# Tail of the last batch's output stage: half of the product made token-major, partial sums turned by vector transposes and DMA

A Trainium2 kernel in Tile, reviewed for correctness before it was run.

## The reference

~~~python
import numpy as np
import jax
import jax.numpy as jnp
def _softmax(x, axis=-1):
    return jax.nn.softmax(x, axis=axis)
def _gelu(x):
    return jax.nn.gelu(x, approximate=True)
def _silu(x):
    return jax.nn.silu(x)
def _sigmoid(x):
    return jax.nn.sigmoid(x)
def _layernorm(x, axis=-1, eps=1e-05):
    m = jnp.mean(x, axis=axis, keepdims=True)
    v = jnp.var(x, axis=axis, keepdims=True)
    return (x - m) / jnp.sqrt(v + eps)
def _scatter_add(tgt, idx, src, axis=0):
    return tgt.at[idx].add(src)
def _segment_sum(src, seg, n):
    return jax.ops.segment_sum(src, seg, n)
kernel_name = 'mk_prb_d1_jaxref_r4_2f3741'
def setup_inputs(seed: int=0):
    np.random.seed(seed)
    _w = jnp.asarray
    def _L0_attn_setup():
        import jax, jax.numpy as jnp
        import numpy as np
        B, N, C, H = (8, 1024, 256, 16)
        D = C // H
        EPS = 1e-12
        def _l2norm(x):
            n = jnp.sqrt(jnp.sum(x * x, axis=-1, keepdims=True))
            return x / jnp.maximum(n, EPS)
        key = jax.random.key(seed)
        ks = jax.random.split(key, 5)
        return {'x': jax.random.normal(ks[0], (B, N, C), dtype=jnp.float32), 'qkv_w': jax.random.normal(ks[1], (C, 3 * C), dtype=jnp.float32) * 0.02, 'qkv_b': jax.random.normal(ks[2], (3 * C,), dtype=jnp.float32) * 0.02, 'proj_w': jax.random.normal(ks[3], (C, C), dtype=jnp.float32) * 0.02, 'proj_b': jax.random.normal(ks[4], (C,), dtype=jnp.float32) * 0.02}
    _L0_attn_in = _L0_attn_setup()
    def _L0_ffn_setup():
        import jax, jax.numpy as jnp
        import numpy as np
        HIDDEN = 256
        INTER = 1024
        key = jax.random.key(seed)
        k1, k2, k3, k4, k5 = jax.random.split(key, 5)
        hidden_states = jax.random.normal(k1, (4, 512, HIDDEN), dtype=jnp.float32)
        W1 = jax.random.normal(k2, (HIDDEN, INTER), dtype=jnp.float32) * (1.0 / np.sqrt(HIDDEN))
        b1 = jax.random.normal(k3, (INTER,), dtype=jnp.float32) * 0.02
        W2 = jax.random.normal(k4, (INTER, HIDDEN), dtype=jnp.float32) * (1.0 / np.sqrt(INTER))
        b2 = jax.random.normal(k5, (HIDDEN,), dtype=jnp.float32) * 0.02
        return {'hidden_states': hidden_states, 'W1': W1, 'b1': b1, 'W2': W2, 'b2': b2}
    _L0_ffn_in = _L0_ffn_setup()
    _d = {'L0_attn_x': _L0_attn_in['x'], 'L0_attn_qkv_w': _L0_attn_in['qkv_w'], 'L0_attn_qkv_b': _L0_attn_in['qkv_b'], 'L0_attn_proj_w': _L0_attn_in['proj_w'], 'L0_attn_proj_b': _L0_attn_in['proj_b'], 'L0_ffn_W1': _L0_ffn_in['W1'], 'L0_ffn_b1': _L0_ffn_in['b1'], 'L0_ffn_W2': _L0_ffn_in['W2'], 'L0_ffn_b2': _L0_ffn_in['b2']}
    _x0 = _d['L0_attn_x']
    _d['L0_attn_x'] = jax.random.normal(jax.random.fold_in(jax.random.key(seed), 1), (8, 1024, 256), dtype=_x0.dtype)
    del _x0
    return _d
def reference(L0_attn_x, L0_attn_qkv_w, L0_attn_qkv_b, L0_attn_proj_w, L0_attn_proj_b, L0_ffn_W1, L0_ffn_b1, L0_ffn_W2, L0_ffn_b2):
    def _L0_attn_ref(x, qkv_w, qkv_b, proj_w, proj_b):
        import jax, jax.numpy as jnp
        import numpy as np
        B, N, C, H = (8, 1024, 256, 16)
        D = C // H
        EPS = 1e-12
        def _l2norm(x):
            n = jnp.sqrt(jnp.sum(x * x, axis=-1, keepdims=True))
            return x / jnp.maximum(n, EPS)
        b, n, c = x.shape
        qkv = (x @ qkv_w + qkv_b).reshape(b, n, 3, H, D)
        qkv = jnp.transpose(qkv, (2, 0, 3, 1, 4))
        q, k, v = (qkv[0], qkv[1], qkv[2])
        q = _l2norm(q)
        k = _l2norm(k)
        kv = jnp.einsum('bhnd,bhne->bhde', k, v)
        out = jnp.einsum('bhnd,bhde->bhne', q, kv)
        out = jnp.transpose(out, (0, 2, 1, 3)).reshape(b, n, c)
        return out @ proj_w + proj_b
    def _L0_ffn_ref(hidden_states, W1, b1, W2, b2):
        import jax, jax.numpy as jnp
        import numpy as np
        HIDDEN = 256
        INTER = 1024
        h = jax.nn.relu(jnp.einsum('bsh,hi->bsi', hidden_states, W1) + b1)
        return jnp.einsum('bsi,ih->bsh', h, W2) + b2
    x = L0_attn_x
    xn = _layernorm(x, axis=-1)
    x = x + _L0_attn_ref(xn, L0_attn_qkv_w, L0_attn_qkv_b, L0_attn_proj_w, L0_attn_proj_b) + _L0_ffn_ref(xn, L0_ffn_W1, L0_ffn_b1, L0_ffn_W2, L0_ffn_b2)
    return x
_drawn_inputs = setup_inputs
def setup_inputs(seed=0):
    import zlib
    import numpy as np
    out = dict(_drawn_inputs(seed))
    spreads = {}
    factors = {'L0_attn_proj_b': 6.418, 'L0_ffn_b1': 8.0, 'L0_ffn_b2': 6.418}
    for name, (base, spread) in spreads.items():
        noise = np.random.default_rng([zlib.crc32(name.encode()), seed]).standard_normal(out[name].shape)
        drawn = base * np.exp(spread * noise) if base else spread * noise
        out[name] = jnp.asarray(drawn.astype(out[name].dtype))
    for name, factor in factors.items():
        out[name] = (out[name] * factor).astype(out[name].dtype)
    return out
~~~

## The kernel before

This version passed the check below.

~~~python
from contextlib import ExitStack
import concourse.bass as bass
import concourse.tile as tile
from concourse import mybir
from concourse.bass import ts
from concourse.masks import make_identity
from concourse._compat import with_exitstack
F32 = mybir.dt.float32
AF = mybir.ActivationFunctionType
ALU = mybir.AluOpType
AX = mybir.AxisListType
@with_exitstack
def kernel_body(
    ctx: ExitStack,
    tc: tile.TileContext,
    x: bass.AP,
    qkv_w: bass.AP,
    qkv_b: bass.AP,
    proj_w: bass.AP,
    proj_b: bass.AP,
    w1: bass.AP,
    b1: bass.AP,
    w2: bass.AP,
    b2: bass.AP,
    out: bass.AP,
):
    nc = tc.nc
    P = 128
    B, N, C = x.shape
    H, D = 16, 16
    assert H * D == C
    INTER = w1.shape[1]
    NT = N // P
    HT = NT // 2
    HN = N // 2
    KC = C // P
    FC = INTER // P
    G = P // D
    S = 32
    R = P // S
    NP, HP = NT // 2, HT // 2
    WARM = 15
    LN_EPS = 1e-5
    L2_EPS = 1e-12
    const = ctx.enter_context(tc.tile_pool(name="const", bufs=1))
    big = ctx.enter_context(tc.tile_pool(name="big", bufs=2))
    one = ctx.enter_context(tc.tile_pool(name="one", bufs=1))
    work = ctx.enter_context(tc.tile_pool(name="work", bufs=2))
    small = ctx.enter_context(tc.tile_pool(name="small", bufs=2))
    psum = ctx.enter_context(tc.tile_pool(name="psum", bufs=7, space=bass.MemoryType.PSUM))
    ps_mix = ctx.enter_context(tc.tile_pool(name="ps_mix", bufs=1, space=bass.MemoryType.PSUM))
    CJ = C // R
    def rows_v(v, b, n):
        return v[b].rearrange("(n p t) c -> n p t c", n=2, p=P)[n]
    def squares_v(v, b, n, j):
        return v[b].rearrange("(n s r t) (j c) -> n j s r t c", n=2, s=S, r=R, j=R)[n, j]
    def bank(shape, name):
        return psum.tile(shape, F32, tag="bank", name=name)
    xs, xqs, xns, xnTs, xSs, hTs, qks, qTs, mixes, Ms, hSs = ({} for _ in range(11))
    def load(b, cuts=(0, HT, NT)):
        if b not in xs:
            xs[b] = xns[b] = one.tile([P, NT, C], F32, tag=f"x{b % 2}", name=f"x_{b}")
        for i, j in zip(cuts, cuts[1:]):
            n = i // HT
            nc.sync.dma_start(
                out=xs[b][:, i:j, :],
                in_=rows_v(x, min(b, B - 1), n)[:, i - n * HT : j - n * HT, :],
            )
    def load_squares(b, halves=(0, 1)):
        xqs[b] = one.tile([P, 2, R, HT, CJ], F32, tag="xq", name=f"xq_{b}")
        for n in halves:
            for j in range(R):
                nc.sync.dma_start(out=xqs[b][ts(j, S), n], in_=squares_v(x, b, n, j))
    ctx.enter_context(tc.manual_schedule())
    wqkv_sb = const.tile([P, KC, 3 * C], F32, tag="wqkv", name="wqkv_sb")
    qkvb_sb = const.tile([P, 3 * C], F32, tag="qkvb", name="qkvb_sb")
    def load_wqkv(cols, queue=nc.sync):
        for k in range(KC):
            queue.dma_start(out=wqkv_sb[:, k, cols], in_=qkv_w[ts(k, P), cols])
    def load_qkvb(cols):
        nc.sync.dma_start(out=qkvb_sb[:, cols], in_=qkv_b[cols].partition_broadcast(P))
    of_qk, of_v = slice(0, 2 * C), slice(2 * C, 3 * C)
    load(0, (0, 1, 2, 4))
    load_qkvb(of_qk)
    load(0, (4, 6, 8))
    w1_sb = const.tile([P, KC, INTER], F32, tag="w1", name="w1_sb")
    for k in reversed(range(KC)):
        nc.sync.dma_start(out=w1_sb[:, k, :], in_=w1[ts(k, P), :])
    load_wqkv(of_v)
    load_qkvb(of_v)
    projw_sb = const.tile([P, KC, C], F32, tag="projw", name="projw_sb")
    w2_sb = const.tile([P, FC, C], F32, tag="w2", name="w2_sb")
    ob = const.tile([P, 3, 2], F32, tag="ob", name="ob")
    def load_halves(dst, w):
        src = w.rearrange("(k p) (j m c) -> m j p k c", p=P, m=2, c=S)
        for m in range(2):
            for j in range(R):
                nc.sync.dma_start(out=dst[:, :, (m * R + j) * S : (m * R + j + 1) * S], in_=src[m, j])
    def load_rest():
        load_halves(w2_sb, w2)
        load_halves(projw_sb, proj_w)
        for i, v in enumerate((proj_b, b2)):
            for j in range(R):
                nc.sync.dma_start(
                    out=ob[ts(j, S), i, :],
                    in_=v.rearrange("(j m c) -> j c m", m=2, c=S)[j],
                )
    mean = one.tile([P, P], F32, tag="Mt", name="mean")
    nc.vector.memset(mean, 1.0 / P)
    ident = const.tile([P, P], F32, tag="ident", name="ident")
    make_identity(nc, ident)
    eps_sb = const.tile([P, 1], F32, tag="eps", name="eps_sb")
    nc.vector.memset(eps_sb, LN_EPS)
    root = const.tile([P, 1], F32, tag="root", name="root")
    nc.scalar.activation(root, eps_sb, AF.Sqrt)
    load_wqkv(of_qk, nc.scalar)
    ones = const.tile([P, 1], F32, tag="ones", name="ones")
    nc.vector.memset(ones, 1.0)
    blk = const.tile([P, G], F32, tag="blk", name="blk")
    nc.vector.tensor_reduce(blk, ident.rearrange("p (g d) -> p g d", d=D), AX.X, ALU.add)
    def sums_of_b(eng, blocks, t):
        b11, b12, b21, b22 = blocks
        for dst, p, q in (
            (t[0], b12, b11), (t[1], b22, t[0]), (b12, b22, b12), (t[2], b21, t[1]),
        ):
            eng.tensor_tensor(dst, p, q, ALU.subtract)
    def sums_of_a(eng, blocks, s1, s2, s4, s3=True):
        a11, a12, a21, a22 = blocks
        eng.tensor_tensor(s1, a21, a22, ALU.add)
        eng.tensor_tensor(s2, s1, a11, ALU.subtract)
        eng.tensor_tensor(s4, a12, s2, ALU.subtract)
        if s3:
            eng.tensor_tensor(a21, a11, a21, ALU.subtract)
    HM, FH, HC = INTER // 2, FC // 2, C // 2
    w1t = const.tile([P, 3, HM], F32, tag="w1t", name="w1t")
    w2t = const.tile([P, 3, FH, HC], F32, tag="w2t", name="w2t")
    def sums_of_w1():
        sums_of_b(
            nc.gpsimd, [w1_sb[:, k, ts(m, HM)] for k in range(2) for m in range(2)],
            [w1t[:, i, :] for i in range(3)],
        )
    def sums_of_w2():
        sums_of_b(
            nc.gpsimd, [w2_sb[:, ts(k, FH), ts(m, HC)] for k in range(2) for m in range(2)],
            [w2t[:, i, :, :] for i in range(3)],
        )
    def sum_of_biases():
        nc.gpsimd.tensor_tensor(ob[:, 2, :], ob[:, 0, :], ob[:, 1, :], ALU.add)
    def halves(tt):
        return [tt[:, k, ts(n, HP), :, :] for n in range(2) for k in range(2)]
    def sums_of_x(b, part):
        a11, a12, a21, a22 = halves(xnTs[b])
        if part == 0:
            xSs[b] = [
                one.tile([P, HP, P, 2], F32, tag=f"xS{i}", name=f"xS{i}_{b}") for i in (1, 2)
            ]
            s1, s2 = xSs[b]
            nc.gpsimd.tensor_tensor(s1, a21, a22, ALU.add)
            nc.gpsimd.tensor_tensor(s2, s1, a11, ALU.subtract)
            if b > 0:
                s3_of_x(b)
        else:
            s4 = one.tile([P, HP, P, 2], F32, tag="xS4", name=f"xS4_{b}")
            nc.gpsimd.tensor_tensor(s4, a12, xSs[b][1], ALU.subtract)
            xSs[b].append(s4)
    def s3_of_x(b):
        a11, a12, a21, a22 = halves(xnTs[b])
        nc.gpsimd.tensor_tensor(a21, a11, a21, ALU.subtract)
    stats = {}
    def norm_stats(b, tiles):
        for _ in norm_stats_steps(b, tiles):
            pass
    def norm_stats_steps(b, tiles):
        xt, n = xs[b], len(tiles)
        st = work.tile([P, NT, 6], F32, tag="st", name=f"st_{b}_{tiles[0]}")[:, :n, :]
        mv = small.tile([P, NT, 2], F32, tag="mv", name=f"mv_{b}_{tiles[0]}")[:, :n, :]
        for i, t in enumerate(tiles):
            nc.vector.bn_stats(st[:, i, :], xt[:, t, :])
            yield
        for i in range(n):
            nc.vector.bn_aggr(mv[:, i, :], st[:, i, :])
        rstd = small.tile([P, NT], F32, tag="rstd", name=f"rstd_{b}_{tiles[0]}")[:, :n]
        nc.scalar.activation(rstd, mv[:, :, 1], AF.Sqrt, bias=eps_sb)
        for i, t in enumerate(tiles):
            stats[b, t] = i, mv, rstd
        yield
    def norm_scale(b, tiles, on_act):
        i, mv, rstd = stats[b, tiles[0]]
        nc.vector.reciprocal(rstd, rstd)
        if on_act:
            nmr = small.tile([P, NT], F32, tag="nmr", name=f"nmr_{b}_{i}")[:, : len(tiles)]
            nc.vector.scalar_tensor_tensor(nmr, mv[:, :, 0], -1.0, rstd, ALU.mult, ALU.mult)
            for t in tiles:
                stats[b, t] += (nmr,)
    def norm_apply(b, tiles):
        for t in tiles:
            xt, xn = xs[b][:, t, :], xns[b][:, t, :]
            i, mv, rstd, *nmr = stats.pop((b, t))
            if nmr:
                nc.scalar.activation(
                    xn, xt, AF.Identity, bias=nmr[0][:, i : i + 1], scale=rstd[:, i : i + 1]
                )
            else:
                nc.vector.tensor_scalar(
                    xn, xt, mv[:, i, 0:1], rstd[:, i : i + 1], ALU.subtract, ALU.mult
                )
    def turn(dst, src, name):
        sq = one.tile([P, R, KC, NP, S, 2], F32, tag="turn", name=f"turn_{name}")
        src = src[:, :, 0:C].rearrange("p (u w) (k j s) -> p j k u w s", w=2, k=KC, s=S)
        for j in range(R):
            nc.vector.transpose(sq[:, j, :, :, :, :].rearrange("p k u s w -> p k u w s"), src[:, j])
            for r in range(R):
                nc.sync.dma_start(
                    out=dst[ts(j, S), :, :, ts(r, S), :], in_=sq[ts(r, S), j, :, :, :, :]
                )
            yield
    turns = {}
    def turn_x(b):
        if b not in xnTs:
            xnTs[b] = big.tile([P, KC, NP, P, 2], F32, tag="xnT", name=f"xnT_{b}")
            turns["x", b] = turn(xnTs[b], xns[b], f"x_{b}")
        next(turns["x", b])
    def project(b, within={}, behind={}, held_to=0):
        xnT = xnTs[b]
        if b not in qks:
            qks[b] = one.tile([P, NT, 2 * C], F32, tag="qk", name=f"qk_{b}")
        qk = qks[b]
        late, held, adds = [], [], []
        for h in range(2):
            ss = small.tile([P, HT, 2 * H], F32, tag="ssk" if h else "ssq", name=f"ss_{b}_{h}", bufs=1)
            for s in range(2):
                norms_of[b, h, s] = ss[:, :, ts(s, H)]
            for i in range(HT):
                t = h * HT + i
                pq = bank([P, 512], f"pq_{b}_{t}")
                for kc in range(KC):
                    nc.tensor.matmul(
                        pq, xnT[:, kc, t // 2, :, t % 2], wqkv_sb[:, kc, 0 : 2 * C],
                        start=(kc == 0), stop=(kc == KC - 1), skip_group_check=True,
                    )
                    if kc == 0:
                        within.get(t, lambda: None)()
                adds.append(
                    lambda t=t, pq=pq: nc.vector.tensor_tensor(
                        qk[:, t, :], pq, qkvb_sb[:, 0 : 2 * C], ALU.add
                    )
                )
                while adds and t > 0:
                    adds.pop(0)()
                def square(t=t, ss=ss, i=i):
                    sq = work.tile([P, 2 * C], F32, tag="yt", name=f"sq_{b}_{t}")
                    nc.scalar.activation(sq, qk[:, t, :], AF.Square)
                    return lambda: nc.vector.tensor_reduce(
                        ss[:, i, :], sq.rearrange("p (g d) -> p g d", d=D), AX.X, ALU.add
                    )
                held.append(square)
                while held and t >= held_to:
                    late.append(held.pop(0)())
                    while len(late) > 1:
                        late.pop(0)()
                behind.get(t, lambda: None)()
        while late:
            late.pop(0)()
    norms_of = {}
    def invert(ss):
        nc.vector.tensor_scalar_max(ss, ss, L2_EPS * L2_EPS)
        nc.scalar.activation(ss, ss, AF.Sqrt)
        nc.vector.reciprocal(ss, ss)
    def norms_of_first(s):
        parts = [norms_of[0, h, s] for h in range(2)]
        for p in parts:
            nc.vector.tensor_scalar_max(p, p, L2_EPS * L2_EPS)
        yield
        for p in parts:
            nc.scalar.activation(p, p, AF.Sqrt)
        yield
        for p in parts:
            nc.vector.reciprocal(p, p)
        yield
    wt = const.tile([P, 3, C], F32, tag="wt", name="wt")
    dbias = const.tile([P, C], F32, tag="dbias", name="dbias")
    def sums_of_wqk():
        nc.gpsimd.tensor_tensor(dbias, qkvb_sb[:, 0:C], qkvb_sb[:, C : 2 * C], ALU.subtract)
        sums_of_b(
            nc.gpsimd, [wqkv_sb[:, k, ts(m, C)] for k in range(2) for m in range(2)],
            [wt[:, i, :] for i in range(3)],
        )
    def part_of_qk(b, n, g, m):
        return qks[b][:, n * HT + 2 * g : n * HT + 2 * g + 2, ts(m, C)]
    def squares_of(b, n, g, m, ss):
        sq = work.tile([P, 2, C], F32, tag="yt", name=f"sq_{b}_{n}_{g}_{m}")
        nc.scalar.activation(sq, part_of_qk(b, n, g, m), AF.Square)
        return lambda: nc.vector.tensor_reduce(
            ss[:, n * HT + 2 * g : n * HT + 2 * g + 2, :],
            sq.rearrange("p w (g d) -> p w g d", d=D), AX.X, ALU.add,
        )
    def project_by_sums(b, within=()):
        xnT, xS = xnTs[b], xSs[b]
        ss = small.tile([P, NT, H], F32, tag="ssk", name=f"ssk_{b}", bufs=1)
        a11, a12, s3, a22 = halves(xnT)
        s1, s2, s4 = xS
        b11, t3, b21, b22 = (wqkv_sb[:, k, ts(m, C)] for k in range(2) for m in range(2))
        t1, t2, t4 = (wt[:, i, :] for i in range(3))
        bq, bk = (
            qkvb_sb[:, ts(m, C)].unsqueeze(1).to_broadcast([P, 2, C]) for m in range(2)
        )
        def mm(dst, a, rhs, g, start, stop):
            for w in range(2):
                nc.tensor.matmul(
                    dst[:, w, :], a[:, g, :, w], rhs, start=start and w == 0, stop=stop,
                    skip_group_check=True,
                )
        def add(dst, p, q):
            nc.vector.tensor_tensor(dst, p, q, ALU.add)
            return dst
        def tmp(name, g):
            pool = work if name == "u2" else one
            return pool.tile([P, 2, C], F32, tag=name, name=f"{name}_q_{b}_{g}")
        banks = []
        for g, order in enumerate(("cade", "aedc")):
            banks.append({s: bank([P, 2, C], f"pq{s}_{b}_{g}") for s in order})
        u2s, late = [], []
        for g in range(2):
            a, c_, d, e = (banks[g][s] for s in "acde")
            mm(a, a11, b11, g, True, False)
            u1 = add(tmp("u1", g), a, bk)
            for step in within[:1] if g == 0 else ():
                step()
            mm(e, s1, t1, g, True, False)
            mm(c_, s2, t2, g, True, True)
            u2 = add(tmp("u2", g), c_, u1)
            u2s.append(u2)
            mm(d, s3, t3, g, True, False)
            u3 = add(tmp("u3", g), d, u2)
            if g == 0:
                for step in within[1:]:
                    step()
                qks[b] = one.tile([P, NT, 2 * C], F32, tag="qk", name=f"qk_{b}")
            add(part_of_qk(b, 1, g, 1), e, u3)
            while late:
                late.pop(0)()
            late.append(squares_of(b, 1, g, 1, ss))
        for g in range(2):
            a, c_, d, e = (banks[g][s] for s in "acde")
            mm(a, a12, b21, g, False, True)
            add(part_of_qk(b, 0, g, 0), a, bq)
            mm(d, a22, t4, g, False, True)
            add(part_of_qk(b, 1, g, 0), d, u2s[g])
            mm(e, s4, b22, g, False, True)
            add(part_of_qk(b, 0, g, 1), e, u2s[g])
            while late:
                late.pop(0)()
            late.append(squares_of(b, 0, g, 1, ss))
        late.pop(0)()
        q1 = qks[b][:, HT:NT, 0:C]
        nc.gpsimd.tensor_tensor(
            q1, q1, dbias.unsqueeze(1).to_broadcast([P, HT, C]), ALU.add
        )
        invert(ss)
        for h in range(2):
            norms_of[b, h, 1] = ss[:, ts(h, HT), :]
            scale(nc.gpsimd, b, h, 1)
    def norms_of_q(b):
        ss = small.tile([P, NT, H], F32, tag="ssq", name=f"ssq_{b}", bufs=1)
        late = []
        for n in range(2):
            for g in range(2):
                late.append(squares_of(b, n, g, 0, ss))
                if len(late) == 2:
                    late.pop(0)()
        late.pop(0)()
        invert(ss)
        for h in range(2):
            norms_of[b, h, 0] = ss[:, ts(h, HT), :]
    def scale(eng, b, h, s):
        part = qks[b][:, ts(h, HT), ts(s, C)].rearrange("p t (g d) -> p t g d", d=D)
        eng.tensor_tensor(
            part, part,
            norms_of[b, h, s].unsqueeze(3).to_broadcast([P, HT, H, D]), ALU.mult,
        )
    def turn_q(b):
        if b not in qTs:
            qTs[b] = one.tile([P, KC, NP, P, 2], F32, tag="qT", name=f"qT_{b}")
            turns["q", b] = turn(qTs[b], qks[b], f"q_{b}")
        next(turns["q", b])
    def fold_bias_of_v():
        wv = wqkv_sb[:, :, of_v]
        of_rows = bank([P, C], "of_rows")
        nc.tensor.matmul(of_rows, mean, wv[:, 0, :], start=True, stop=True)
        yield
        a = one.tile([P, C], F32, tag="ksum", name="a")
        nc.vector.scalar_tensor_tensor(
            a, qkvb_sb[:, of_v], 1.0 / P, of_rows, ALU.mult, ALU.subtract
        )
        yield
        nc.vector.tensor_tensor(wv, wv, a.unsqueeze(1).to_broadcast([P, KC, C]), ALU.add)
        yield
    def shift(b):
        part = xns[b][:, :, 0:P]
        nc.scalar.activation(part, part, AF.Identity, bias=ones)
    def mix_g(b):
        qk, xn = qks[b], xns[b]
        gp = ps_mix.tile([P, KC, C], F32, tag="mix", name=f"gp_{b}")
        for f in range(KC):
            for t in range(NT):
                nc.tensor.matmul(
                    gp[:, f, :], xn[:, t, ts(f, P)], qk[:, t, C : 2 * C],
                    start=(t == 0), stop=(t == NT - 1),
                )
        gT = one.tile([P, KC, C], F32, tag="gT", name=f"gT_{b}")
        nc.scalar.copy(gT, gp)
        mixes[b] = gT
    gsums = {}
    def blocks_of_xn(b):
        return [xns[b][:, ts(n, HT), ts(f, P)] for f in range(KC) for n in range(2)]
    def blocks_of_kn(b):
        return [
            qks[b][:, ts(n, HT), C + f * P : C + (f + 1) * P] for n in range(2) for f in range(KC)
        ]
    def g_sums(b, part):
        a11, a12, a21, a22 = blocks_of_xn(b)
        b11, b12, b21, b22 = blocks_of_kn(b) if part else [None] * 4
        def tile_of(tag, name):
            return one.tile([P, HT, P], F32, tag=tag, name=f"g{name}_{b}")
        def sub(dst, p, q, op=ALU.subtract):
            nc.gpsimd.tensor_tensor(dst, p, q, op)
        if part == 0:
            s2 = tile_of("gs2", "s2")
            sub(a21, a11, a21)
            sub(s2, a22, a21)
            gsums[b] = [s2]
        elif part == 1:
            gs = one.tile([P, 4, HT, P], F32, tag="turn", name=f"gs_{b}")
            s1, s4, t1, t2 = (gs[:, i] for i in range(4))
            sub(t1, b12, b11)
            sub(s1, gsums[b][0], a11, ALU.add)
            sub(t2, b22, t1)
            sub(b12, b22, b12)
            gsums[b] += [s1, s4, t1, t2]
        else:
            s2, s1, s4, t1, t2 = gsums[b]
            t4 = tile_of("u1", "t4")
            sub(t4, b21, t2)
            sub(s4, a12, s2)
            gsums[b] = [s1, s2, s4, t1, t2, t4]
    def mix_g_by_sums(b):
        a11, a12, s3, a22 = blocks_of_xn(b)
        b11, t3, b21, b22 = blocks_of_kn(b)
        s1, s2, s4, t1, t2, t4 = gsums.pop(b)
        a = ps_mix.tile([P, P], F32, tag="mix", name=f"gpa_{b}")
        c_, d, e = (bank([P, P], f"gp{s}_{b}") for s in "cde")
        us = one.tile([P, 3, P], F32, tag="u3", name=f"u_g_{b}")
        def mm(dst, l, r, start, stop):
            for t in range(HT):
                nc.tensor.matmul(
                    dst, l[:, t, :], r[:, t, :], start=start and t == 0,
                    stop=stop and t == HT - 1, skip_group_check=True,
                )
        def add(dst, p, q):
            nc.vector.tensor_tensor(dst, p, q, ALU.add)
        mm(a, a11, b11, True, False)
        nc.scalar.copy(us[:, 0], a)
        mm(e, s1, t1, True, False)
        mm(c_, s2, t2, True, True)
        add(us[:, 1], c_, us[:, 0])
        mm(d, s3, t3, True, False)
        add(us[:, 2], d, us[:, 1])
        gT = one.tile([P, KC, C], F32, tag="gT", name=f"gT_{b}")
        add(gT[:, 1, P:C], e, us[:, 2])
        mm(a, a12, b21, False, True)
        nc.scalar.copy(gT[:, 0, 0:P], a)
        mm(d, a22, t4, False, True)
        add(gT[:, 1, 0:P], d, us[:, 1])
        mm(e, s4, b22, False, True)
        add(gT[:, 0, P:C], e, us[:, 1])
        mixes[b] = gT
    def mix_kv(b):
        gT = mixes.pop(b)
        kvp = ps_mix.tile([P, KC, P], F32, tag="mix", name=f"kvp_{b}")
        for c in range(KC):
            cols = slice(2 * C + c * P, 2 * C + (c + 1) * P)
            for f in range(KC):
                nc.tensor.matmul(
                    kvp[:, c, :], wqkv_sb[:, f, cols], gT[:, f, ts(c, P)],
                    start=(f == 0), stop=(f == KC - 1),
                )
        kvm = one.tile([P, KC, P], F32, tag="Mt", name=f"kvm_{b}")
        for c in range(KC):
            nc.vector.tensor_tensor(
                kvm[:, c, :].rearrange("p (g d) -> p g d", d=D),
                kvp[:, c, :].rearrange("p (g d) -> p g d", d=D),
                blk.unsqueeze(2).to_broadcast([P, G, D]), ALU.mult,
            )
        mixes[b] = kvm
    def mix_m(b):
        kvm = mixes.pop(b)
        mp = ps_mix.tile([P, KC, C], F32, tag="mix", name=f"mp_{b}")
        for c in range(KC):
            nc.tensor.matmul(mp[:, c, :], kvm[:, c, :], projw_sb[:, c, :], start=True, stop=True)
        M = one.tile([P, KC, C], F32, tag="M", name=f"M_{b}")
        Mt = one.tile([P, 3, HC], F32, tag="Mt", name=f"Mt_{b}")
        Ms[b] = M, Mt
        nc.vector.tensor_copy(M, mp)
        sums_of_b(
            nc.gpsimd, [M[:, k, ts(m, HC)] for k in range(2) for m in range(2)],
            [Mt[:, i, :] for i in range(3)],
        )
    def hidden(b):
        xnT, xS = xnTs[b], xSs[b]
        hT = one.tile([P, FC, NP, P, 2], F32, tag="hT", name=f"hT_{b}")
        hTs[b] = hT
        a11, a12, s3, a22 = halves(xnT)
        s1, s2, s4 = xS
        hSs[b] = hS = one.tile([P, 3, FH + 1, HP, P, 2], F32, tag="hS", name=f"hS_{b}")
        def mm(dst, lhsT, rhs, start, stop):
            nc.tensor.matmul(dst, lhsT, rhs, start=start, stop=stop, skip_group_check=True)
        def block(i, n, m):
            return hT[:, i + m * FH, ts(n, HP), :, :]
        def relu(i, n, m, src):
            fc = i + m * FH
            nc.scalar.activation(
                block(i, n, m), src, AF.Relu, bias=b1_sb[:, fc : fc + 1]
            )
        def add(dst, p, q):
            nc.vector.tensor_tensor(dst, p, q, ALU.add)
            return dst
        def tmp(name):
            pool = work if name[:2] == "u2" else one
            return pool.tile([P, HP, P, 2], F32, tag=name[:2], name=f"{name}_{b}")
        held = {}
        def first(i):
            a, c_, d = (bank([P, HP, P, 2], f"ph{s}_{b}_{i}") for s in "acd")
            lo = ts(i, P)
            mm(a, w1_sb[:, 0, lo], a11, True, False)
            u1 = tmp(f"u1_{i}")
            nc.scalar.copy(u1, a)
            mm(c_, w1t[:, 1, lo], s2, True, True)
            u2 = add(tmp(f"u2_{i}"), c_, u1)
            mm(d, w1_sb[:, 0, HM + i * P : HM + (i + 1) * P], s3, True, False)
            u3 = add(tmp(f"u3_{i}"), d, u2)
            held[i] = [a, d, u2, u3]
        def fifth(i):
            e = bank([P, HP, P, 2], f"phe_{b}_{i}")
            mm(e, w1t[:, 0, ts(i, P)], s1, True, False)
            relu(i, 1, 1, add(block(i, 1, 1), e, held[i].pop()))
            held[i].append(e)
        def last(i):
            a, d, u2, e = held.pop(i)
            lo = ts(i, P)
            mm(a, w1_sb[:, 1, lo], a12, False, True)
            relu(i, 0, 0, a)
            mm(d, w1t[:, 2, lo], a22, False, True)
            relu(i, 1, 0, add(block(i, 1, 0), d, u2))
            mm(e, w1_sb[:, 1, HM + i * P : HM + (i + 1) * P], s4, False, True)
            relu(i, 0, 1, add(block(i, 0, 1), e, u2))
        def sums_of_h(i):
            sums_of_a(
                nc.vector if b == B - 1 and i == FH - 1 else nc.gpsimd,
                [block(i, n, k) for n in range(2) for k in range(2)],
                *(hS[:, s, i] for s in range(3)),
            )
        by_sums = b < B - 1
        small_steps = first_steps(b) if b == 0 else later_steps(b)
        steps = [lambda: first(0), lambda: fifth(0)]
        for i in range(FH):
            if i + 1 < FH:
                steps += [lambda i=i: first(i + 1)]
            steps += [lambda i=i: last(i)]
            if i + 1 < FH:
                steps += [lambda i=i: fifth(i + 1)]
        of_h = {3: (0,), 6: (1,), 9: () if by_sums else (2,), 11: (2, 3) if by_sums else (3,)}
        for n, step in enumerate(steps):
            step()
            if by_sums and n == 10:
                sums_of_x(b + 1, 0)
            if by_sums and n == 11:
                sums_of_x(b + 1, 1)
            for i in of_h.get(n, ()):
                sums_of_h(i)
            for small in small_steps.get(n, ()):
                small()
    def first_steps(b):
        lo, hi, fold = range(HT), range(HT, NT), fold_bias_of_v()
        of_k, of_q = norms_of_first(1), norms_of_first(0)
        return {
            0: [lambda: load_squares(b), lambda: norm_apply(b + 1, lo)],
            1: [lambda: next(of_k)] * 3 + [lambda h=h: scale(nc.gpsimd, b, h, 1) for h in range(2)],
            2: [lambda: shift(b)],
            4: [
                lambda: norm_stats(b + 1, hi), lambda: norm_scale(b + 1, hi, True),
                lambda: norm_apply(b + 1, hi), lambda: next(of_q), lambda: next(of_q),
                lambda: next(of_q), lambda: mix_g(b), lambda: next(fold),
            ] + [lambda: turn_x(b + 1)] * R,
            5: [lambda: next(fold), lambda: next(fold), sums_of_wqk, sum_of_biases]
            + [lambda h=h: scale(nc.gpsimd, b, h, 0) for h in range(2)],
            6: [lambda: shift(b + 1)],
            7: [lambda: mix_kv(b)],
            8: [lambda: g_sums(b + 1, 0)],
            10: [lambda: mix_m(b), lambda: turn_q(b)],
            11: [lambda: turn_q(b), lambda: load(b + 2)],
        }
    def later_steps(b):
        return {
            0: [lambda: g_sums(b + 1, 0)] if b + 1 < B else [],
            1: [lambda: mix_kv(b)],
            2: [lambda: scale(nc.vector, b, 0, 0)],
            3: [lambda: scale(nc.vector, b, 1, 0)],
            4: [lambda: mix_m(b)],
            5: [lambda: turn_q(b)],
            6: [lambda: turn_q(b)],
            7: [lambda: turn_q(b)],
            8: [lambda: turn_q(b)],
            11: [lambda: sums_of_q(b)],
        }
    def sums_of_q(b):
        sums_of_a(
            nc.vector if b == B - 1 else nc.gpsimd,
            halves(qTs[b]), *(hSs[b][:, s, FH] for s in range(3)),
        )
    def product(dst, lhs, rhs, start, stop):
        for n, (l, r) in enumerate(zip(lhs, rhs)):
            nc.tensor.matmul(
                dst, l, r, start=start and n == 0, stop=stop and n == len(lhs) - 1,
                skip_group_check=True,
            )
    def second(b, early=lambda: None, between=lambda: None):
        xq, hT, hS, qT, (M, Mt) = xqs[b], hTs[b], hSs[b], qTs[b], Ms[b]
        a11, a12, s3, a22 = (
            [hT[:, i + k * FH, ts(n, HP), :, :] for i in range(FH)] + [qT[:, k, ts(n, HP), :, :]]
            for n in range(2) for k in range(2)
        )
        s1, s2, s4 = ([hS[:, s, i] for i in range(FH + 1)] for s in range(3))
        b11, t3, b21, b22 = (
            [w2_sb[:, i + k * FH, ts(m, HC)] for i in range(FH)] + [M[:, k, ts(m, HC)]]
            for k in range(2) for m in range(2)
        )
        t1, t2, t4 = ([w2t[:, s, i, :] for i in range(FH)] + [Mt[:, s, :]] for s in range(3))
        def tmp(name):
            pool = work if name in ("u2", "yt") else one
            return pool.tile([P, HP, P, 2], F32, tag=name, name=f"{name}_o_{b}")
        def add(dst, p, q):
            nc.vector.tensor_tensor(dst, p, q, ALU.add)
            return dst
        def turn_back(n, m, y):
            yt = tmp("yt").rearrange("p a b c -> p (a b c)").rearrange(
                "p (u w r c) -> p u w r c", w=2, r=R, c=S
            )
            nc.vector.transpose(
                yt.rearrange("p u w r c -> p u r w c"),
                y.rearrange("p u (s r) w -> p u r w s", r=R),
            )
            xh = xq[:, n, :, :, ts(m, S)].rearrange("p r t c -> p t r c")
            eng = nc.vector if b == B - 1 and m == 1 else nc.gpsimd
            eng.tensor_tensor(xh, xh, yt.rearrange("p u w r c -> p (u w) r c"), ALU.add)
        def join(n, m, bank_, u):
            y = tmp("y")
            nc.vector.scalar_tensor_tensor(y, bank_, ob[:, 2, m : m + 1], u, ALU.add, ALU.add)
            turn_back(n, m, y)
        def store(n):
            for j in range(R):
                queue = nc.scalar if b == B - 1 and j % 2 else nc.sync
                queue.dma_start(out=squares_v(out, b, n, j), in_=xq[ts(j, S), n])
        def back_on_pe(m, y, tiles, name):
            tp = bank([P, HT, R, S], f"tp{name}_{b}")
            for t in tiles:
                nc.tensor.transpose(
                    tp[:, t].rearrange("p j c -> p (j c)"), y[:, t // 2, :, t % 2], ident
                )
            xh = xs[B].rearrange("p (n t) (j m c) -> n m p t j c", n=2, m=2, c=S)[1, m]
            at = slice(tiles[0], tiles[-1] + 1)
            nc.vector.tensor_tensor(xh[:, at], xh[:, at], tp[:, at], ALU.add)
        a, c_, d, e = (bank([P, HP, P, 2], f"po{s}_{b}") for s in "acde")
        if b < B - 1:
            parts = [lambda r: r]
        else:
            parts = [lambda r: r[:, 0], lambda r: r[:, 1, :, 0], lambda r: r[:, 1, :, 1]]
        ds = [parts[0](d)] + [
            part(bank([P, HP, P, 2], f"po{s}_{b}")) for s, part in zip("fg", parts[1:])
        ]
        product(a, b11, a11, True, False)
        u1 = tmp("u1")
        nc.scalar.copy(u1, a)
        product(c_, t2, s2, True, True)
        u2 = add(tmp("u2"), c_, u1)
        early()
        u3 = tmp("u3")
        for du, part in zip(ds, parts):
            product(du, t3, [part(r) for r in s3], True, False)
            add(part(u3), du, part(u2))
        between()
        product(e, t1, s1, True, False)
        if b < B - 1:
            join(1, 1, e, u3)
        else:
            y22 = tmp("u1")
            nc.vector.scalar_tensor_tensor(y22, e, ob[:, 2, 1:2], u3, ALU.add, ALU.add)
        yield
        product(a, b21, a12, False, True)
        y = tmp("y")
        nc.scalar.activation(y, a, AF.Identity, bias=ob[:, 2, 0:1])
        turn_back(0, 0, y)
        product(e, b22, s4, False, True)
        join(0, 1, e, u2)
        store(0)
        if b < B - 1:
            product(d, t4, a22, False, True)
            join(1, 0, d, u2)
            store(1)
        else:
            back_on_pe(1, y22, range(HT), "o22")
            y21 = tmp("y")
            def last_store(t, n):
                (nc.sync if t + n == HT else nc.scalar).dma_start(
                    out=rows_v(out, b, 1)[:, t : t + n, :], in_=xs[B][:, HT + t : HT + t + n, :]
                )
            for k in range(len(ds) + 1):
                if k < len(ds):
                    part = parts[k]
                    product(ds[k], t4, [part(r) for r in a22], False, True)
                    nc.vector.scalar_tensor_tensor(
                        part(y21), ds[k], ob[:, 2, 0:1], part(u2), ALU.add, ALU.add
                    )
                if k == 1:
                    back_on_pe(0, y21, (0, 1), "o21_0")
                    last_store(0, 2)
                elif k > 1:
                    back_on_pe(0, y21, (k,), f"o21_{k}")
                    last_store(k, 1)
        yield
    warm = bank([P, HT, P], "warm")
    nc.tensor.matmul(warm[:, 0, :], mean, mean, start=True, stop=True)
    def keep_warm(n):
        for i in range(n):
            nc.tensor.transpose(warm[:, i % HT, :], ident, ident)
    keep_warm(WARM)
    xnTs[0] = big.tile([P, KC, NP, P, 2], F32, tag="xnT", name="xnT_0")
    def turn_tile(t):
        tp = bank([P, KC, P], f"tpx_{t}")
        for kc in range(KC):
            nc.tensor.transpose(tp[:, kc, :], xns[0][:, t, ts(kc, P)], ident)
        nc.scalar.copy(xnTs[0][:, :, t // 2, :, t % 2], tp)
    def scale_and_apply(t):
        norm_scale(0, (t,), False)
        norm_apply(0, (t,))
    norm_stats(0, (0,))
    norm_scale(0, (0,), False)
    i, mv, rstd = stats.pop((0, 0))
    for kc in range(KC):
        part = xs[0][:, 0, ts(kc, P)]
        nc.vector.tensor_scalar(part, part, mv[:, i, 0:1], rstd[:, i : i + 1], ALU.subtract, ALU.mult)
    norm_stats_1 = norm_stats_steps(0, (1,))
    for kc in range(KC):
        tp = bank([P, P], f"tpx_0_{kc}")
        nc.tensor.transpose(tp, xns[0][:, 0, ts(kc, P)], ident)
        nc.scalar.copy(xnTs[0][:, kc, 0, :, 0], tp)
        for _ in norm_stats_1:
            pass
    keep_warm(2)
    scale_and_apply(1)
    norm_stats(0, (2,))
    sums_of_w1()
    def tile_1():
        turn_tile(1)
        norm_stats(0, (3,))
        scale_and_apply(2)
        scale_and_apply(3)
    b1_sb = const.tile([P, FC], F32, tag="b1", name="b1_sb")
    def tiles_2_3():
        norm_stats(0, (4, 5))
        for t in (2, 3):
            turn_tile(t)
        norm_stats(0, (6, 7))
        for pair in ((4, 5), (6, 7)):
            norm_scale(0, pair, False)
            norm_apply(0, pair)
    def tiles_4_to_7():
        for t in range(HT, NT):
            turn_tile(t)
        sums_of_x(0, 0)
        sums_of_x(0, 1)
    load(1)
    nc.sync.dma_start(out=b1_sb, in_=b1.rearrange("(k p) -> p k", p=P))
    of_next = norm_stats_steps(1, range(HT))
    project(
        0, {0: tile_1, 1: tiles_2_3, 3: tiles_4_to_7},
        {t: lambda n=n: [next(of_next) for _ in range(n)] for t, n in ((3, 1), (4, 1), (5, 1), (6, 2))}
        | {7: lambda: norm_scale(1, range(HT), True)},
        3,
    )
    load_rest()
    s3_of_x(0)
    sums_of_w2()
    for b in range(B):
        if b > 0:
            load_squares(b, (0,) if b == B - 1 else (0, 1))
            if b + 2 < B:
                load(b + 2)
            if b == B - 1:
                load(B, (HT, NT))
        hidden(b)
        if b == 0:
            def last_turn():
                turn_q(0)
                sums_of_q(0)
            project_by_sums(1, [lambda: turn_q(0), last_turn])
        elif b + 1 < B:
            project_by_sums(b + 1)
        if b + 1 < B:
            g_sums(b + 1, 1)
            def early():
                if b + 2 < B:
                    norm_stats(b + 2, range(NT))
                    norm_scale(b + 2, range(NT), True)
            out_parts = second(b, early, lambda: g_sums(b + 1, 2))
        else:
            out_parts = second(b)
        next(out_parts)
        if b + 1 < B:
            mix_g_by_sums(b + 1)
        if b + 2 < B:
            norm_apply(b + 2, range(NT))
            for _ in range(R):
                turn_x(b + 2)
        if b + 1 < B:
            norms_of_q(b + 1)
        next(out_parts)
        if b + 2 < B:
            shift(b + 2)
_INS = [
    "L0_attn_x", "L0_attn_qkv_w", "L0_attn_qkv_b", "L0_attn_proj_w", "L0_attn_proj_b",
    "L0_ffn_W1", "L0_ffn_b1", "L0_ffn_W2", "L0_ffn_b2",
]
_OUTS = [((8, 1024, 256), "float32")]
def kernel(**inputs):
    import numpy as _np
    import concourse.bacc as _bacc
    import concourse.tile as _tile
    from concourse import mybir as _mybir
    from concourse.bass_utils import run_bass_kernel_spmd as _run
    nc = _bacc.Bacc("TRN2", target_bir_lowering=False, num_devices=1)
    arrays, args = {}, []
    for name in _INS:
        a = _np.ascontiguousarray(inputs[name])
        arrays[f"in_{name}_dram"] = a
        args.append(nc.dram_tensor(f"in_{name}_dram", a.shape, _mybir.dt.from_np(a.dtype), kind="ExternalInput").ap())
    for i, (shape, dtype) in enumerate(_OUTS):
        dt = _mybir.dt.from_np(_np.dtype(dtype))
        args.append(nc.dram_tensor(f"out_{i}_dram", shape, dt, kind="ExternalOutput").ap())
    with _tile.TileContext(nc) as tc:
        kernel_body(tc, *args)
    r = _run(nc, [arrays], core_ids=[0])
    got = tuple(r.results[0][f"out_{i}_dram"] for i in range(len(_OUTS)))
    return got[0]
~~~

## The change

The last batch has nothing after it to hide its output stage, so the change gives it a separate path, `last_second`. For the second token half, the early sums (`u2` plus bias, and `u2` plus the fifth product plus bias) are turned to row layout by 32x32 vector transposes and block-moving DMAs while TensorE keeps working. The two late products (`s3`·`t3` and `a22`·`t4`) are computed token-major, so each PSUM bank adds straight onto the residual rows and each row tile is stored once it is complete. Other batches keep the old path, without the last-batch special cases.

~~~diff
--- before.py
+++ after.py
@@ -649,84 +649,131 @@
                 yt.rearrange("p u w r c -> p u r w c"),
                 y.rearrange("p u (s r) w -> p u r w s", r=R),
             )
             xh = xq[:, n, :, :, ts(m, S)].rearrange("p r t c -> p t r c")
-            eng = nc.vector if b == B - 1 and m == 1 else nc.gpsimd
-            eng.tensor_tensor(xh, xh, yt.rearrange("p u w r c -> p (u w) r c"), ALU.add)
+            nc.gpsimd.tensor_tensor(xh, xh, yt.rearrange("p u w r c -> p (u w) r c"), ALU.add)
         def join(n, m, bank_, u):
             y = tmp("y")
             nc.vector.scalar_tensor_tensor(y, bank_, ob[:, 2, m : m + 1], u, ALU.add, ALU.add)
             turn_back(n, m, y)
         def store(n):
             for j in range(R):
-                queue = nc.scalar if b == B - 1 and j % 2 else nc.sync
-                queue.dma_start(out=squares_v(out, b, n, j), in_=xq[ts(j, S), n])
-        def back_on_pe(m, y, tiles, name):
-            tp = bank([P, HT, R, S], f"tp{name}_{b}")
-            for t in tiles:
-                nc.tensor.transpose(
-                    tp[:, t].rearrange("p j c -> p (j c)"), y[:, t // 2, :, t % 2], ident
-                )
-            xh = xs[B].rearrange("p (n t) (j m c) -> n m p t j c", n=2, m=2, c=S)[1, m]
-            at = slice(tiles[0], tiles[-1] + 1)
-            nc.vector.tensor_tensor(xh[:, at], xh[:, at], tp[:, at], ALU.add)
+                nc.sync.dma_start(out=squares_v(out, b, n, j), in_=xq[ts(j, S), n])
+        def last_second():
+            turned = one.tile([P, 4, HT * P], F32, tag="turn", name="turned")
+            rows = xs[B].rearrange("p (n t) (j m c) -> n m p t j c", n=2, m=2, c=S)[1]
+            def squares(m, y):
+                nc.vector.transpose(
+                    turned[:, m].rearrange("p (u w r c) -> p u r w c", w=2, r=R, c=S),
+                    y.rearrange("p u (r s) w -> p u r w s", r=R),
+                )
+            def moves(m, queue, some):
+                src = turned[:, m].rearrange("p (t r c) -> p t r c", r=R, c=S)
+                dst = turned[:, 2 + m].rearrange("p (t j c) -> p t j c", j=R, c=S)
+                for i in some:
+                    r, j = divmod(i, R)
+                    queue.dma_start(out=dst[ts(r, S), :, j, :], in_=src[ts(j, S), :, r, :])
+            def add_rows(m, src, t=slice(0, HT)):
+                xh = rows[m][:, t]
+                nc.vector.tensor_tensor(xh, xh, src, ALU.add)
+            def add_turned(m):
+                add_rows(m, turned[:, 2 + m].rearrange("p (t j c) -> p t j c", j=R, c=S))
+            a, c_, e = (bank([P, HP, P, 2], f"po{s}_{b}") for s in "ace")
+            product(a, b11, a11, True, False)
+            u1 = tmp("u1")
+            nc.scalar.copy(u1, a)
+            product(c_, t2, s2, True, True)
+            u2 = add(tmp("u2"), c_, u1)
+            y21 = tmp("y")
+            nc.scalar.activation(y21, u2, AF.Identity, bias=ob[:, 2, 0:1])
+            squares(0, y21)
+            moves(0, nc.sync, range(12))
+            moves(0, nc.scalar, range(12, 16))
+            product(e, t1, s1, True, False)
+            y22 = tmp("u1")
+            nc.vector.scalar_tensor_tensor(y22, e, ob[:, 2, 1:2], u2, ALU.add, ALU.add)
+            squares(1, y22)
+            moves(1, nc.scalar, range(10))
+            moves(1, nc.sync, range(10, 16))
+            yield
+            product(a, b21, a12, False, True)
+            y = tmp("y")
+            nc.vector.tensor_scalar_add(y, a, ob[:, 2, 0:1])
+            turn_back(0, 0, y)
+            product(e, b22, s4, False, True)
+            y = tmp("y")
+            nc.vector.scalar_tensor_tensor(y, e, ob[:, 2, 1:2], u2, ALU.add, ALU.add)
+            toks = {}
+            def tok_product(t, rhs, lhs, start):
+                if start:
+                    toks[t] = bank([P, P], f"tok_{t}")
+                for n, (l, r) in enumerate(zip(lhs, rhs)):
+                    nc.tensor.matmul(
+                        toks[t], l[:, t // 2, :, t % 2], r, start=start and n == 0,
+                        stop=not start and n == FH, skip_group_check=True,
+                    )
+            def add_tok(m, t):
+                add_rows(m, toks[t].rearrange("p (j c) -> p j c", c=S), t)
+            def store_row(t, queue):
+                queue.dma_start(
+                    out=rows_v(out, b, 1)[:, t : t + 1, :], in_=xs[B][:, HT + t : HT + t + 1, :]
+                )
+            tok_product(0, t3, s3, True)
+            tok_product(1, t3, s3, True)
+            yt = tmp("yt").rearrange("p a b c -> p (a b c)").rearrange(
+                "p (u w r c) -> p u w r c", w=2, r=R, c=S
+            )
+            nc.vector.transpose(
+                yt.rearrange("p u w r c -> p u r w c"),
+                y.rearrange("p u (s r) w -> p u r w s", r=R),
+            )
+            add_tok(1, 0)
+            xh = xq[:, 0, :, :, ts(1, S)].rearrange("p r t c -> p t r c")
+            nc.vector.tensor_tensor(xh, xh, yt.rearrange("p u w r c -> p (u w) r c"), ALU.add)
+            for j in range(R):
+                queue = nc.scalar if j % 2 else nc.sync
+                queue.dma_start(out=squares_v(out, b, 0, j), in_=xq[ts(j, S), 0])
+            add_tok(1, 1)
+            add_turned(0)
+            tok_product(2, t3, s3, True)
+            add_tok(1, 2)
+            tok_product(0, t4, a22, False)
+            add_turned(1)
+            add_tok(0, 0)
+            store_row(0, nc.sync)
+            tok_product(3, t3, s3, True)
+            add_tok(1, 3)
+            for t in range(1, HT):
+                tok_product(t, t4, a22, False)
+                add_tok(0, t)
+                store_row(t, nc.scalar if t == 2 else nc.sync)
+            yield
+        if b == B - 1:
+            yield from last_second()
+            return
         a, c_, d, e = (bank([P, HP, P, 2], f"po{s}_{b}") for s in "acde")
-        if b < B - 1:
-            parts = [lambda r: r]
-        else:
-            parts = [lambda r: r[:, 0], lambda r: r[:, 1, :, 0], lambda r: r[:, 1, :, 1]]
-        ds = [parts[0](d)] + [
-            part(bank([P, HP, P, 2], f"po{s}_{b}")) for s, part in zip("fg", parts[1:])
-        ]
         product(a, b11, a11, True, False)
         u1 = tmp("u1")
         nc.scalar.copy(u1, a)
         product(c_, t2, s2, True, True)
         u2 = add(tmp("u2"), c_, u1)
         early()
-        u3 = tmp("u3")
-        for du, part in zip(ds, parts):
-            product(du, t3, [part(r) for r in s3], True, False)
-            add(part(u3), du, part(u2))
+        product(d, t3, s3, True, False)
+        u3 = add(tmp("u3"), d, u2)
         between()
         product(e, t1, s1, True, False)
-        if b < B - 1:
-            join(1, 1, e, u3)
-        else:
-            y22 = tmp("u1")
-            nc.vector.scalar_tensor_tensor(y22, e, ob[:, 2, 1:2], u3, ALU.add, ALU.add)
+        join(1, 1, e, u3)
         yield
         product(a, b21, a12, False, True)
         y = tmp("y")
         nc.scalar.activation(y, a, AF.Identity, bias=ob[:, 2, 0:1])
         turn_back(0, 0, y)
         product(e, b22, s4, False, True)
         join(0, 1, e, u2)
         store(0)
-        if b < B - 1:
-            product(d, t4, a22, False, True)
-            join(1, 0, d, u2)
-            store(1)
-        else:
-            back_on_pe(1, y22, range(HT), "o22")
-            y21 = tmp("y")
-            def last_store(t, n):
-                (nc.sync if t + n == HT else nc.scalar).dma_start(
-                    out=rows_v(out, b, 1)[:, t : t + n, :], in_=xs[B][:, HT + t : HT + t + n, :]
-                )
-            for k in range(len(ds) + 1):
-                if k < len(ds):
-                    part = parts[k]
-                    product(ds[k], t4, [part(r) for r in a22], False, True)
-                    nc.vector.scalar_tensor_tensor(
-                        part(y21), ds[k], ob[:, 2, 0:1], part(u2), ALU.add, ALU.add
-                    )
-                if k == 1:
-                    back_on_pe(0, y21, (0, 1), "o21_0")
-                    last_store(0, 2)
-                elif k > 1:
-                    back_on_pe(0, y21, (k,), f"o21_{k}")
-                    last_store(k, 1)
+        product(d, t4, a22, False, True)
+        join(1, 0, d, u2)
+        store(1)
         yield
     warm = bank([P, HT, P], "warm")
     nc.tensor.matmul(warm[:, 0, :], mean, mean, start=True, stop=True)
     def keep_warm(n):
~~~

## The check

The check is the build for the chip, then a run in the instruction-level simulator with its race detector on. The run must end, and the outputs must be finite and agree with the reference within bounds. The ways it can end:

A. it passes
B. a data race: two accesses to the same memory (SBUF, PSUM or DRAM) that nothing orders, a PSUM bank conflict among them
C. a semaphore race: a wait that different increments can meet, or an increment or clear that is not ordered with a wait and can change what the wait sees
D. deadlock or hang: instructions wait on each other for ever, whether the build finds the cycle, the simulator stops, or the run times out
E. NaN or inf turns up in an output or on the way
F. wrong values: finite, but they differ from the reference by more than the check allows
G. a read of memory that was never written or still holds another tile's data, or an access out of bounds
H. the build refuses the kernel: no space, an operand or instruction that the hardware rules do not allow, or a check of the builder such as low-precision accumulation
I. the chip stops the program with an error

## The review, before the run

**Algebra.** With p7 = s3·t3, p4 = a22·t4 and p5 = s1·t1, the old code gave c22 = u2+p7+p5 and c21 = u2+p7+p4.
- `y21` is u2 + bias and `y22` is p5 + bias + u2.
- `add_tok(1, t)` reads the bank holding p7. `add_tok(0, t)` reads it after p4 has accumulated, so m=0 receives p7+p4.
- Each bias is added once. c11 and c12 keep their formulas.

**Layout of the turned sums.** This place deserves the least trust.
- `squares` splits the token partition as `(r s)`, where `turn_back` uses `(s r)`. Partition 32j+s of `turned[:, m]` at (u,w,r,c) holds y[32j+c, u, 32r+s, w].
- `moves` copies `src[ts(j, S), :, r, :]` to `dst[ts(r, S), :, j, :]`. Partition 32r+s is then the token partition, and the free order is (t,j,c).
- `rows[m]` is (p,t,j,c) over columns `(j m c)`, the order `load_halves` gave the weight columns. These agree.
- Ranges 0–11 and 12–15 cover m=0; 0–9 and 10–15 cover m=1. Every one of the 16 blocks is written before `add_turned` reads them.
- The transpose output has the same four free dims as in `turn_back`. On the input u and r merge, so it needs no more dims than before.

**Token-major products.** `l[:, t // 2, :, t % 2]` is a stride-2 [128,128] stationary operand, the form `project` already uses. The list has FH+1 = 5 entries, so `n == FH` is the last one.

**PSUM.** The banks are a, c, e and tok_0 to tok_3: seven tiles for `bufs=7`. Hidden's banks all have their last reader earlier in the code, so no slot wait points forward.
- Each tok tile owns its bank, so its start flag clears nobody else's written-bits. The second pass runs with start False, on columns whose bits are set.
- DVE reads the bank between the passes. Tile orders that read against the next matmul, as it already did for `a` and `d`.
- Each vector add takes at most one PSUM operand.

**SBUF slots.** `turned` is 4·512·4 = 8 KiB, exactly the size of the other `turn` tiles. Its predecessor, the q_7 squares tile, has its last DMAs in hidden's step 8.
- The tag `y` is used three times in turn: y21 is read by `squares(0)`, c11 by `turn_back`, c12 by the final transpose. Each reader precedes the next writer.
- `y22` takes the `u1` slot only after `u2` has consumed u1.
- `u2` has its own tag in `work` and stays live until c12. No tag grows.

**DMA overlap.** Moves for m=0 read bytes 0–2047 and write 4096–6143 of each partition. `squares(1)` writes 2048–4095 and moves for m=1 write 6144–8191. Moves of one m write interleaved but disjoint runs, as `turn` already does.

**Queues and deadlock.** ACT issues its moves after its last activation, so it holds no later compute back. `squares(1)` needs no ACT instruction behind those moves. Every wait on either queue points to an earlier instruction. Mixed sync and scalar DMAs already occurred in the accepted version.

**Stores.** Row 0 follows `add_tok(1, 0)`, both `add_turned` calls and `add_tok(0, 0)`. Rows 1–3 follow their m=1 adds, both turned adds and their own m=0 add. Each `store_row` therefore sees all four contributions. Half 0 is stored after the GpSimd m=0 add and the DVE m=1 add, on disjoint columns. All rows of both halves are written.

**Uninitialised reads.** `load(B, (HT, NT))` fills only half 1 of `xs[B]`, and `rows` selects `[1]`. `load_squares(b, (0,))` fills only half 0 of `xq`, and only half 0 is used.

**Generator protocol.** `yield from last_second()` yields twice, matching the two `next(out_parts)` calls.

**Other batches.** They keep `nc.gpsimd` adds, sync stores and the one-part d product, as before.

**Numerics.** Everything is fp32; only the order of summation moves.

Remaining doubt is an unseen builder rule, or DMA semaphores shared between two busy queues.

A 0.91, B 0.02, C 0.01, D 0.01, E 0.005, F 0.02, G 0.01, H 0.01, I 0.005

Forecast: A.

## The result

The version passed the check. It also gave the right result on a Trainium2 chip.

## Which parts matter

Each of these was run through the same check:

- the change without its part at lines 653 to 654 (from `eng = nc.vector if b == B - 1 and m == 1 else nc.gpsimd`) of the kernel before: passed the check
- the change without its part at lines 661 to 679 (from `queue = nc.scalar if b == B - 1 and j % 2 else nc.sync`) of the kernel before: read memory that it had not written, or went out of bounds ("RuntimeError: Attempt to read data for sbuf tensor xq_7_3528 (id: 504) accessed memory that's potentially conflicting with /   - xq_6_3135 (line 70, id: 448)")

## Why

**The last batch's residual, the one place where a run failed.** The loop calls `load_squares(b, (0,) if b == B - 1 else (0, 1))`, so for `b == B - 1` only half 0 of `xq` is filled. Half 1 of the residual sits in row layout in `xs[B]`, loaded by `load(B, (HT, NT))`. The changed code keeps to this: `turn_back(0, 0, y)` and the final m=1 add touch `xq[:, 0, ...]` only, and `add_rows` works on `rows`, which selects half 1 of `xs[B]`.

The guard `if b == B - 1:`, with `yield from last_second()` and `return` in it, keeps the last batch off the ordinary path. The run without the part at lines 661 to 679 has no such guard, while the later lines are already the simplified ones. There the last batch reaches `join(1, 1, e, u3)`. That call runs `turn_back` with n=1 and reads `xq[:, 1, ...]`, which nothing wrote. The pool `one` has one slot per tag, so those bytes still belong to the previous batch's tile. The tool names that pair: `xq_7_3528` against `xq_6_3135`. It does not print the instruction, but this is the first read of half 1 in code order.

**The engine choice in `turn_back`.** The run without the part at lines 653 to 654 passed. In the new code the last batch calls `turn_back` only with m=0, so the old condition `b == B - 1 and m == 1` is never true. That part is tidying.

**Turned sums.** `squares` splits the tokens as `(r s)`, so partition 32j+s of `turned[:, m]` holds channel c of block j for token 32r+s. `moves` sends block (j, r) to partitions `ts(r, S)` at free index j, giving token on partition and `(t j c)` along it, as `rows[m]` has it. Ranges 12+4 and 10+6 cover all 16 blocks. Splitting `(s r)` as in `turn_back`, or dropping a block, would give misplaced values or an unwritten read; not run.

**Token-major banks.** For each t, `add_tok(1, t)` reads s3·t3 before `tok_product(t, t4, a22, False)` accumulates onto it, and `add_tok(0, t)` reads the sum. Tile orders the read against the later matmul because both touch one bank. Each `toks[t]` has a bank of its own, so a start flag there clears no other group's written-bits. The Trainium skill's page "PSUM — Partial Sum Buffer" says that such a clearing loses a partial sum with no error. A second pass with start True would add only a22·t4, without s3·t3, to columns m=0; adding m=1 after the second pass would put a22·t4 where it does not belong. Neither was run.

**Counts.** Banks a, c, e and four tok tiles make seven, equal to `bufs=7`, so `last_second` does not need one slot for two of its own tiles. `turned` is 4·512·4 bytes = 8 KiB, the size of the other `turn` tiles. Each of the three `y` tiles has its reader before the next one's first write.

**Not settled.** The runs test only whole parts. They do not isolate the block moves, the split over two queues, or the order of the token products. That these hold in the whole rests on the passing check and the tracing above. Whether the change is faster is not shown.

## On a chip

The simulator pass alone would leave open real DMA completion timing over the two queues and what persistent PSUM bits do on silicon; the Trainium skill's page "PSUM — Partial Sum Buffer" says the bits outlive a kernel. The one chip result reported for this version was right, and every token bank starts with a start-flagged matmul in the code. Nothing shown gives the number of chip runs.

## The review in hindsight

The forecast was right. The step nearest to what the runs tested is: "`load_squares(b, (0,))` fills only half 0 of `xq`, and only half 0 is used." The run without the part at lines 661 to 679 breaks exactly that pairing and stops on `xq_7_3528`. The review checked it from the two load calls and the `[1]` in `rows`.

The layout section, which the review named as deserving the least trust, was traced index by index from `squares` through `moves` to `rows`, and the passing comparison agrees with it.

One gap is small. The review treats the removed engine choice under "Other batches"; under "Stores" it names the engines of the last batch's two adds, but it does not say why the removed condition no longer matters there. The answer is one line of code: in that batch `turn_back` is called only as `turn_back(0, 0, y)`, so m is never 1. The run without that part passed, which fits.

## What to carry to other kernels

When one trip of a loop gets its own path, list which buffers that trip's loads fill only in part, and check that no shared helper on its path reads the rest. A partly filled tile in a one-slot tag can still cover its predecessor's bytes, and the simulator refuses most reads of them, as it did here. When a PSUM bank is read between two accumulating passes, give each group its own bank, or set the start flag only on the first matmul issued in that bank and quadrant and keep the groups on disjoint columns, and check which sum each read takes, because the Trainium skill's PSUM page says a wrongly cleared written-bit raises no error.
